# A change to a kernel

A Trainium2 kernel in raw Bass. Each change is traced through the code before it is run; then its result is given, and at the end why.

## The inputs

The reference program's inputs, by name, type and shape:

~~~text
x: float32 [16, 112, 256]
cond_1024: float32 [16, 256]
ctx_1024: float32 [16, 375, 256]
L0_xcond_attn1_wq: float32 [256, 1024]
L0_xcond_attn1_wk: float32 [256, 1024]
L0_xcond_attn1_wv: float32 [256, 1024]
L0_xcond_attn1_wo: float32 [1024, 256]
L0_xcond_attn1_bo: float32 [256]
L0_xcond_attn2_wq: float32 [256, 1024]
L0_xcond_attn2_wk: float32 [256, 1024]
L0_xcond_attn2_wv: float32 [256, 1024]
L0_xcond_attn2_wo: float32 [1024, 256]
L0_xcond_attn2_bo: float32 [256]
L0_xcond_ff_w1: float32 [256, 2048]
L0_xcond_ff_b1: float32 [2048]
L0_xcond_ff_w2: float32 [1024, 256]
L0_xcond_ff_b2: float32 [256]
L0_xcond_norm1_w: float32 [256, 512]
L0_xcond_norm1_b: float32 [512]
L0_xcond_norm2_w: float32 [256, 512]
L0_xcond_norm2_b: float32 [512]
L0_xcond_norm3_w: float32 [256, 512]
L0_xcond_norm3_b: float32 [512]
L0_ffn_router_w: float32 [256, 64]
L0_ffn_shared_gate_w: float32 [256, 128]
L0_ffn_shared_up_w: float32 [256, 128]
L0_ffn_shared_down_w: float32 [128, 256]
L0_ffn_expert_gate_k: float32 [64, 256, 128]
L0_ffn_expert_up_k: float32 [64, 256, 128]
L0_ffn_expert_down_k: float32 [64, 128, 256]
L1_xcond_ln1_w: float32 [256]
L1_xcond_ln1_b: float32 [256]
L1_xcond_ln2_w: float32 [256]
L1_xcond_ln2_b: float32 [256]
L1_xcond_Wq: float32 [1024, 256]
L1_xcond_Wkv: float32 [2048, 256]
L1_xcond_Wo: float32 [256, 1024]
L1_ffn_W1: float32 [8, 256, 1024]
L1_ffn_b1: float32 [8, 1024]
L1_ffn_W2: float32 [8, 1024, 256]
L1_ffn_b2: float32 [8, 256]
L1_ffn_Wr: float32 [256, 8]
L1_ffn_br: float32 [8]
~~~

## The kernel

This version passes the check below. Parts that the changes do not touch are left out, as marked.

~~~python
from contextlib import ExitStack
import concourse.bass as bass
from concourse import mybir
F32 = mybir.dt.float32
I32 = mybir.dt.int32
ALU = mybir.AluOpType
ACT = mybir.ActivationFunctionType
AXX = mybir.AxisListType.X
PE, DVE = mybir.EngineType.PE, mybir.EngineType.DVE
B, T, D = 16, 112, 256
S = 375
H, DH = 16, 64
INNER = H * DH
P = 128
DC = D // P
IC = INNER // P
SC = 125
NS = S // SC
KV = S + T
KC = 122
NK = 4
DFF = 1024
FC = DFF // P
EPS = 1e-5
QSCALE = 1.0 / 8.0
TOK = B * T
RSQRT_SEED = float(0x5F3759DF)
class Tally:
# ... lines 29 to 40 left out
    def enter(self, i, per):
        self.off += self.k
        if self.k:
            self.start, self.k = self.base + self.k, 0
        elif self.start is None:
            self.start = self.base
        self.per = per
        self.base = self.start + i * per
    def leave(self, turns):
        assert self.k == self.per, (self.k, self.per)
        self.base, self.k, self.off = self.start + turns * self.per, 0, self.off + self.k
        self.start = None
class Experts:
    def __init__(self, n, experts, topk, ring, wsize):
        self.n, self.E, self.K, self.R, self.wsize = n, experts, topk, ring, wsize
# ... lines 56 to 61 left out
        self.m2 = i % 2
        self.j = unroll * turn + i
def build(nc, a, out, stop=None):
    with ExitStack() as ctx:
        def sb(name, shape, dt=F32):
            return ctx.enter_context(nc.sbuf_tensor(name, shape, dt))
        def ps(name, shape):
            return ctx.enter_context(nc.psum_tensor(name, shape, F32))
        def sem(name):
            return ctx.enter_context(nc.semaphore(name))
        X = sb("X", [T, B, D])
        W = sb("W", [P, 22528])
        ident = sb("ident", [P, P])
        condT = sb("condT", [P, DC, B])
        cols = sb("cols", [P, 100])
# ... lines 77 to 83 left out
        v1 = sb("v1", [P, 1, INNER])
        qT2 = qT1
        kT2 = sb("kT2", [P, IC, KV])
        v2 = sb("v2", [SC, NK, INNER])
        ctxT = sb("ctxT", [P, DC, KV])
# ... lines 89 to 101 left out
        spreadL = norms[:].rearrange("t i (h d) -> t (i h) d", h=4)
        ctxr, ctxn = (v[0:SC].rearrange("p c n -> p (c n)")[:, 0:NS * D].rearrange("p (c d) -> p c d", c=NS)
                      for v in (kT1, v1))
        latn = R2
        affL = sb("affL", [P, 4, B])
        cst, cmv = sb("cst", [P, 4, 6]), sb("cmv", [P, 4, 2])
        cve, crt, cry = sb("cve", [P, 4]), sb("crt", [P, 4]), sb("cry", [P, 4])
        st, mv = sb("st", [P, B, 6]), sb("mv", [P, B, 2])
        ve, rt, ry = sb("ve", [P, B]), sb("rt", [P, B]), sb("ry", [P, B])
        L0E, L1E = Experts(0, 64, 8, 8, 768), Experts(1, 8, 1, 4, 5376)
        L1RUN = TOK // P + L1E.E - 1
        ones = sb("ones", [P, P])
        before = sb("before", [P, P])
# ... lines 115 to 150 left out
        ids = sb("ids", [P, L0E.NBLK], I32)
        idc = sb("idc", [P, 4], I32)
        st8 = sb("st8", [T, 2, 8], I32)
# ... lines 154 to 159 stand in the diff
        ysb = flat[:, 2304:3328].rearrange("p (u d) -> p u d", u=4)
        shw = W[:, 14336:15104]
# ... lines 162 to 166 left out
        psG = ps("psG", [P, 4, 512])
        psT = ps("psT", [P, 2, 512])
        psO = ps("psO", [P, 2, 512])
# ... lines 170 to 174 left out
        wqL, wkvL, woL = wview(0, 2, 1024), wview(2048, 2, 2048), wview(6144, 8, 256)
        NB, FB = 0, 12
        LN1W, LN1B, LN2W, LN2B = 28, 30, 32, 34
# ... lines 178 to 185 left out
        act_full, act_evac = sem("act_full"), sem("act_evac")
        dve_full, dve_evac = sem("dve_full"), sem("dve_evac")
# ... lines 188 to 192 left out
        dve_step, pool_step = sem("dve_step"), sem("pool_step")
# ... lines 194 to 196 left out
        wL_in, ctxr_in = sem("wL_in"), sem("ctxr_in")
        ctx_stats, lat_stats, lat_ready = sem("ctx_stats"), sem("lat_stats"), sem("lat_ready")
        x3_done = sem("x3_done")
        sh_in = sem("sh_in")
        def wait_apart(eng, s, value):
            value = value if isinstance(value, int) else eng.snap(eng.to_reg(value))
            eng.wait_ge(consts, 1)
            eng.wait_ge(s, value)
        def inverse_root(engine, chain, y, var, t, v):
            chain(engine.tensor_scalar(v, var, EPS, None, ALU.add))
            chain(engine.tensor_scalar(y.bitcast(I32), v.bitcast(I32), -0.5, RSQRT_SEED, ALU.mult, ALU.add))
            for _ in range(3):
                chain(engine.tensor_tensor(t, y, y, ALU.mult))
                chain(engine.tensor_tensor(t, t, v, ALU.mult))
                chain(engine.tensor_scalar(t, t, -0.5, 1.5, ALU.mult, ALU.add))
                chain(engine.tensor_tensor(y, y, t, ALU.mult))
        def inverse_root_column(engine, note, chain, y, var, t, v):
            for i in range(1, 3):
                note(engine.tensor_scalar(v[:, i:i + 1], var, EPS, 64.0 / 4 ** i, ALU.add, ALU.mult))
            chain(engine.tensor_scalar(v[:, 0:1], var, EPS, 64.0, ALU.add, ALU.mult))
            chain(engine.tensor_scalar(y.bitcast(I32), v[:, 0:1].bitcast(I32), -0.5, RSQRT_SEED - 2.0 ** 31, ALU.mult,
                                       ALU.add))
            for i in range(3):
                chain(engine.tensor_scalar(t, y, y, v[:, i:i + 1], ALU.mult, ALU.mult))
                chain(engine.tensor_scalar(y, t, -3.0, y, ALU.add, ALU.mult))
# ... lines 222 to 287 left out
        ACTL_JOBS, DVEL_JOBS = 10, 11
# ... lines 289 to 292 left out
        S0, S1 = Signals(0, L0E.R), Signals(1, L1E.R)
        hd = nc.dram_tensor("normed_rows", (TOK, D), F32, kind="Internal").ap()
# ... lines 295 to 304 left out
        def _(sp):
# ... lines 306 to 323 left out
            sp.dma_start(ctxT[:, :, 0:S], a["ctxT"][0].rearrange("(c p) s -> p c s", p=P)).then_inc(ctx_in, 16)
# ... lines 325 to 333 left out
            def store_rows(r):
                sp.wait_ge(S0.normed, r + 1)
                sp.dma_start(hd.rearrange("(b t) d -> b t d", t=T)[bass.ds(r, 1)].rearrange("o t d -> (o t) d"),
                             hrow[:]).then_inc(S0.h_stored, 16)
            def next_context(b):
                sp.wait_ge(dve_evac, JOBS_BEFORE + DVE_JOBS * b + V2_JOB)
                sp.dma_start(ctxT[:, :, 0:S],
                             a["ctxT"][bass.ds(b + 1, 1)].rearrange("o (c p) s -> p (o c) s", p=P)).then_inc(ctx_in, 16)
            next_context(0)
            with sp.Fori(1, B - 1) as b:
                store_rows(b - 1)
# ... lines 345 to 350 stand in the diff
                sp.wait_ge(s.tables, 1)
                def weights(turn, i, wait):
                    rank = l.R * turn + i
                    if wait:
                        last = sp.value_load(lrow[0:1, bass.ds(rank - l.R, 1)], min_val=0, max_val=l.NBLK)
                        sp.wait_ge(s.y_full, last + 1)
                    e = sp.value_load(rrow[0:1, bass.ds(rank, 1)], min_val=0, max_val=l.E - 1)
                    dst = W[:, RING + i * l.wsize:RING + (i + 1) * l.wsize]
                    sp.dma_start(dst, a["ew0"][bass.ds(e, 1)].rearrange("o p n -> (o p) n")).then_inc(s.ring_in[i], 16)
# ... lines 360 to 379 left out
            def experts1(l, s):
# ... lines 381 to 388 left out
                for e in range(4, l.E):
                    last = sp.value_load(lrow[0:1, e - 4:e - 3], min_val=0, max_val=l.NBLK)
                    sp.wait_ge(s.y_done, last + 1)
                    weights1(e)
                    if e > 4:
                        arrived1(e - 1)
                arrived1(l.E - 1)
# ... lines 396 to 402 stand in the diff
            weights1(1)
            def context_of(b):
                sp.wait_ge(lat_ready, b)
                sp.dma_start(ctxr[:], a["ctx"][bass.ds(b, 1)].rearrange("o (c p) d -> p (o c) d", p=SC)).then_inc(ctxr_in, 16)
            def store_rows1(r):
# ... lines 408 to 413 stand in the diff
                context_of(b)
                store_rows1(b - 3)
# ... lines 416 to 419 left out
            for g in range(0, B, 4):
                sp.wait_ge(S1.combined, g + 4)
                sp.dma_start(out[g:g + 4].rearrange("b t d -> t b d"), X[:, g:g + 4, :]).then_inc(out_done, 16)
            sp.wait_ge(out_done, 16 * B // 4)
        @block.gpsimd
        def _(pool):
            nc.gpsimd.memset(ident[:], 0.0).then_inc(consts, 1)
# ... lines 427 to 441 left out
            def chain(ins):
                ins.then_inc(pool_step, 1)
                wait_apart(pool, pool_step, step.next())
            def note(ins):
                ins.then_inc(pool_step, 1)
                step.next()
            def norm1(b):
                one = bass.ds(b, 1)
                xb = X[:, one, :].rearrange("t o d -> t (o d)")
                chain(nc.gpsimd.tensor_tensor(xs, xb, mu1[:, one].broadcast_to([T, D]), ALU.subtract))
                chain(nc.gpsimd.tensor_tensor(xn, xs, rs1[:, one].broadcast_to([T, D]), ALU.mult))
                nc.gpsimd.tensor_tensor(xnb, xn, rows[:, 0, :], ALU.add)
                nc.gpsimd.tensor_tensor(hn1, xn, rs2[:, one].broadcast_to([T, D]), ALU.mult).then_inc(hn1_ready, 1)
            pool.wait_ge(small_in, 96)
# ... lines 456 to 461 stand in the diff
                nc.gpsimd.tensor_copy(mur[:, bass.ds(r, 1)], mv[0:T, 1, 0:1])
                nc.gpsimd.tensor_copy(rsr[:, bass.ds(r, 1)], ry[0:T, 1:2])
                wait_apart(pool, S0.h_stored, 16 * r + 16)
                chain(nc.gpsimd.tensor_tensor(hrow[:], X[:, bass.ds(r, 1), :].rearrange("t o d -> t (o d)"),
                                              mv[0:T, 1, 0:1].broadcast_to([T, D]), ALU.subtract))
                nc.gpsimd.tensor_tensor(hrow[:], hrow[:], ry[0:T, 1:2].broadcast_to([T, D]), ALU.mult).then_inc(S0.normed, 1)
# ... lines 468 to 476 left out
            def batch(b, first, last):
                if not first:
                    normalise_tile(b - 1)
                wait_apart(pool, dve_evac, JOBS_BEFORE + DVE_JOBS * b + R1_JOB)
# ... lines 481 to 485 left out
                wait_apart(pool, dve_evac, JOBS_BEFORE + DVE_JOBS * b + R2_JOB - 2 * last)
# ... lines 487 to 489 left out
                if not first:
                    wait_apart(pool, S0.scat_a, 16 * L0E.K * b)
            pool.wait_ge(S0.table_filled, 16 * TABLE[0] // P)
            batch(0, True, False)
            with pool.Fori(1, B - 1) as b:
                step.enter(b - 1, 14)
                batch(b, False, False)
# ... lines 497 to 502 stand in the diff
            rows0 = table[0].rearrange("(n p) o -> n (p o)", p=P)
            for i, n in enumerate((P, L0E.NBLK - P)):
                nc.gpsimd.indirect_dma_start(
                    out=idrow[0:n, i, :], out_offset=None, in_=rows0,
                    in_offset=bass.IndirectOffsetOnAxis(ap=gcol[0:n, i:i + 1], axis=0)).then_inc(S0.idrow_in, 16)
            def gathers1(l, s):
                for j in range(L1RUN):
                    if j >= 4:
                        pool.wait_ge(s.xT_full, j - 3)
                    nc.gpsimd.indirect_dma_start(
                        out=xg[:, j % 4, :], out_offset=None, in_=hd,
                        in_offset=bass.IndirectOffsetOnAxis(ap=ids[:, j:j + 1], axis=0)).then_inc(s.xg_in[j % 4], 16)
            def gathers0(l, s):
                for j in range(l.NBLK):
# ... lines 517 to 523 stand in the diff
                pool.wait_ge(s.ids_in, 1)
                if l.n == 0:
# ... lines 526 to 529 left out
                for i in range(4):
                    pool.wait_ge(s.y_stored[i], 16 * len(range(i, run, 4)) + 16)
            def fetch0(b, reuse):
# ... lines 533 to 537 left out
                for k in range(L0E.K):
                    nc.gpsimd.indirect_dma_start(
                        out=yk[:, k, :], out_offset=None, in_=ydram[0],
                        in_offset=bass.IndirectOffsetOnAxis(ap=st8[:, 0, k:k + 1], axis=0)).then_inc(S0.yk_in[0], 16)
            def fetch1():
                pool.wait_ge(S1.slots_ok, B + 1)
                for b in range(B):
# ... lines 545 to 556 stand in the diff
                inverse_root_column(nc.gpsimd, note, chain, r1, var, rt[0:T, 0:1], ve[0:T, 0:3])
                chain(nc.gpsimd.tensor_tensor(left, var, r1, ALU.mult))
                chain(nc.gpsimd.tensor_tensor(left, left, r1, ALU.mult))
                xb = X[:, bass.ds(b, 1), :].rearrange("t o d -> t (o d)")
                nc.gpsimd.tensor_tensor(latn[:], xb, cmv[0:T, 3, 0:1].broadcast_to([T, D]), ALU.subtract)
                inverse_root_column(nc.gpsimd, note, chain, r2, left, rt[0:T, 0:1], ve[0:T, 0:3])
                chain(nc.gpsimd.tensor_tensor(ry[0:T, 2:3], r1, r2, ALU.mult))
                nc.gpsimd.tensor_tensor(latn[:], latn[:], ry[0:T, 2:3].broadcast_to([T, D]), ALU.mult).then_inc(lat_ready, 1)
            def normalise1(r, reuse=True):
# ... lines 566 to 571 left out
                nc.gpsimd.tensor_tensor(hrow[:], hrow[:], ry[0:T, 1:2].broadcast_to([T, D]), ALU.mult).then_inc(S1.normed, 1)
            def scatter1(r, reuse=True):
# ... lines 574 to 576 left out
                nc.gpsimd.tensor_copy(st8[:, 1, 0:1], sloti[:, bass.ds(r, 1), 1:2].rearrange("t o k -> t (o k)"))
                chain(nc.gpsimd.tensor_copy(stt[:, 1:2], tok[:, bass.ds(r, 1)]))
# ... lines 579 to 590 stand in the diff
                if routed:
                    scatter1(b - 3, routed > 1)
                context_rows(b + 1)
# ... lines 594 to 612 left out
        def _(pe):
            act, dve = Tally(), Tally()
            unit, outs, sums = Tally(), Tally(), Tally()
            ca, cd = Tally(), Tally()
            def bank_for_act():
                n = act.next()
                if not (isinstance(n, int) and n <= 2):
                    pe.wait_ge(act_evac, n - 2)
                return psG[:, act.turn, :]
            def bank_for_dve():
                n = dve.next()
                if not (isinstance(n, int) and n <= 2):
                    pe.wait_ge(dve_evac, n - 2)
                return psG[:, 2 + dve.turn, :]
            def evacuated():
                pe.wait_ge(act_evac, act.now())
                pe.wait_ge(dve_evac, dve.now())
# ... lines 630 to 674 left out
            def attention(qT, kT, v, keys, size, spread, banks={}, fill=None):
# ... lines 676 to 720 left out
            def project_T(wt, hT, n0, nchunks, bank):
                for j in range(nchunks):
                    for c in range(DC):
                        mm = nc.tensor.matmul(bank[:, j * T:(j + 1) * T], wt[:, c, n0 + j * P:n0 + (j + 1) * P],
                                              hT[:, c, :], start=(c == 0), stop=(c == DC - 1))
                return mm
            def keys_T(wt, n0, j, src, n, bank):
                for c in range(DC):
                    mm = nc.tensor.matmul(bank[:, 0:n], wt[:, c, n0 + j * P:n0 + (j + 1) * P], src[:, c, 0:n],
                                          start=(c == 0), stop=(c == DC - 1))
                return mm
# ... lines 732 to 783 left out
            first = True
# ... lines 785 to 792 left out
            first = False
# ... lines 794 to 968 left out
            def tables1():
# ... lines 970 to 984 left out
                nc.tensor.transpose(psO[:, 1, 0:NB_], idrowf[0:NB_, 0, :], ident[0:NB_, 0:NB_]).then_inc(S0.idT_full, 1)
# ... lines 986 to 992 left out
            def blocks0(l, s):
# ... lines 994 to 997 left out
                def weights(c, rank):
                    return W[:, bass.ds(RING + (rank % l.R) * l.wsize + 256 * c, 256)]
                def step(turn, i, lo, hi=0):
                    j = At(turn, i, UNROLL)
# ... lines 1002 to 1008 stand in the diff
                    if lo >= 1 and hi < 2:
                        rank = rank_at(i - 1, l)
# ... lines 1011 to 1017 stand in the diff
                    if lo >= 2 and hi < 3:
                        pe.wait_ge(s.h_done, j.j + 1)
                        nc.tensor.transpose(psT[:, j.m2, 0:P], hh[:, j.m2, :], ident[:]).then_inc(s.hT_full, 1)
                    j = At(turn, i - 3, UNROLL)
                    if lo >= 3:
                        pe.wait_ge(s.hT_done, j.j + 1)
                        if not (isinstance(j.j, int) and j.j < 2):
                            pe.wait_ge(s.y_done, j.j - 1)
# ... lines 1026 to 1036 left out
            def blocks1(l, s):
                pe.wait_ge(s.tables, 1)
                pe.sem_inc(s.y_full, 1)
                def step(turn, i, lo, hi=0):
# ... lines 1041 to 1054 left out
                    if lo >= 1 and hi < 2:
                        rank = rank_at((i - 1) % 4, l)
# ... lines 1057 to 1102 left out
            def transpose_kv(b):
                pe.wait_ge(lat_ready, b + 1)
                for c in range(DC):
                    bank = bank_for_act() if c == 0 else bank_for_dve()
                    for i in range(NS):
                        nc.tensor.transpose(bank[:, i * SC:(i + 1) * SC], ctxn[:, i, c * P:(c + 1) * P],
                                            ident[0:SC, 0:SC])
                    nc.tensor.transpose(bank[:, S:KV], latn[:, c * P:(c + 1) * P],
                                        ident[0:T, 0:T]).then_inc(act_full if c == 0 else dve_full, 1)
            def keysL():
                for j in range(IC):
                    if j % 2 == 0:
                        keys_T(wkvL, 0, j, ctxT, KV, bank_for_act()).then_inc(act_full, 1)
                    else:
                        keys_T(wkvL, 0, j, ctxT, KV, bank_for_dve()).then_inc(dve_full, 1)
            def valuesL(c):
                k0, kn = chunks(KV, KC)[c]
                values(wkvL, INNER, ctxT, k0, kn, 0, bank_for_act()).then_inc(act_full, 1)
                values(wkvL, INNER, ctxT, k0, kn, 1, bank_for_dve()).then_inc(dve_full, 1)
            def queriesL():
                lat = ctxT[:, :, S:KV]
                project_T(wqL, lat, 0, 4, bank_for_act()).then_inc(act_full, 1)
                project_T(wqL, lat, 512, 4, bank_for_dve()).then_inc(dve_full, 1)
            def rest_L(r=None):
                valuesL(1)
                queriesL()
                if r is not None:
                    tile_logits1(r)
                valuesL(2)
# ... lines 1132 to 1144 stand in the diff
                else:
                    banks = held(0, 0)
                if routed:
# ... lines 1148 to 1153 stand in the diff
                project_out(woL, oT, IC)
                if routed:
                    tile_T1(b - 1)
                if more:
# ... lines 1158 to 1184 left out
        def _(act):
            jobs, unit, scaled = Tally(), Tally(), Tally()
            def filled(alone=False):
                wait_apart(act, act_full, jobs.next())
                return psG[:, 0 if alone else jobs.turn, :]
# ... lines 1190 to 1198 left out
            def attention(keys, size):
                nb = len(chunks(keys, size))
                u0 = unit.now()
                def exp(s, i):
                    act.wait_ge(max_ready, u0 + 2 * s + i + 1)
                    h = 2 * s + i
                    nc.scalar.activation(probs[:, 2 * (s % 2) + i, 0:keys], psG[0:T, score_banks(s)[i], 0:keys], ACT.Exp,
                                         bias=nmax[:, h:h + 1], accum_out=rsum[:, h:h + 1]).then_inc(probs_ready, 1)
# ... lines 1207 to 1218 left out
            def copy4(dst, scale=None):
                bank = filled()
                kw = {"scale": scale} if scale else {}
                nc.scalar.activation(dst, bank[:, 0:4 * T].rearrange("p (j t) -> p j t", j=4), ACT.Copy,
                                     **kw).then_inc(act_evac, 1)
            def affine(hT, n, b):
                bank = filled()
                for c in range(DC):
                    e = nc.scalar.activation(hT[:, c, :], bank[:, c * T:(c + 1) * T], ACT.Identity,
                                             bias=aff[:, 4 * n + 2 + c, bass.ds(b, 1)],
                                             scale=aff[:, 4 * n + c, bass.ds(b, 1)])
# ... lines 1230 to 1249 left out
            def batch(b, begin, last):
# ... lines 1251 to 1277 left out
                for half in range(2):
                    bank = filled()
                    for j in range(4):
                        f = 4 * half + j
                        e = nc.scalar.activation(gel[:, f, :], bank[:, j * T:(j + 1) * T], ACT.Gelu,
                                                 bias=cols[:, FB + FC + f:FB + FC + f + 1])
                    e.then_inc(act_evac, 1)
# ... lines 1285 to 1294 left out
            def shared():
                s = S0
                for b in range(1, B + 2):
# ... lines 1298 to 1301 left out
                    if b - 2 >= 0:
                        act.wait_ge(s.sh_hT, b - 1)
                        nc.scalar.activation(hhT[:, b % 2, 0:T], psG[:, 3, 0:T], ACT.Copy).then_inc(s.sh_hTc, 1)
            def route(l, s):
                act.wait_ge(s.scores_ok, 1)
# ... lines 1307 to 1313 stand in the diff
                def step(turn, i, lo, hi=0):
                    j = At(turn, i - 1)
                    if lo >= 1 and hi < 2:
                        act.wait_ge(s.gu_full, j.j + 1)
                        nc.scalar.activation(sg[:, j.m2, :], psG[:, 2 + j.m2, 0:P], ACT.Silu).then_inc(s.sg_done, 1)
                    j = At(turn, i - 3)
# ... lines 1320 to 1326 stand in the diff
                    step(0, i, i)
                with act.Fori(1, l.NBLK // 4) as turn:
# ... lines 1329 to 1332 left out
            def blocks1(l, s):
                for i in range(4):
                    act.sem_inc(s.y_stored[i], 16)
                def step(turn, i, lo, hi=0):
                    j = At(turn, i - 2)
                    if lo >= 2:
                        act.wait_ge(s.hT_full, 2 * j.j + 1)
                        nc.scalar.activation(h1T[:, 0:512], psG[:, 2, :], ACT.Copy).then_inc(s.hT_done, 1)
# ... lines 1341 to 1350 left out
                    if lo >= 2:
                        act.wait_ge(s.y_full, j.j + 2)
                        act.wait_ge(s.y_stored[j.m], 16 * j.turn + 16)
                        act.wait_ge(s.y_done, j.j + 2)
# ... lines 1355 to 1364 left out
            def copy_kv(b):
                bank = filled()
                nc.scalar.activation(ctxT[:, 0, 0:S], bank[:, 0:S], ACT.Identity, bias=cols[:, LN1B:LN1B + 1],
                                     scale=cols[:, LN1W:LN1W + 1])
# ... lines 1369 to 1378 stand in the diff
                nc.scalar.activation(v2[0:kn, c, 0:512], bank[0:kn, :], ACT.Copy).then_inc(act_evac, 1)
            def values_queriesL():
                valuesL(0)
                valuesL(1)
# ... lines 1383 to 1406 stand in the diff
            blocks1(L1E, S1)
        @block.vector
        def _(dve):
            jobs, unit, step, halves, gels = Tally(), Tally(), Tally(), Tally(), Tally()
            def chain(ins):
                ins.then_inc(dve_step, 1)
                wait_apart(dve, dve_step, step.next())
            def note(ins):
                ins.then_inc(dve_step, 1)
                step.next()
            def filled(alone=False):
                dve.wait_ge(dve_full, jobs.next())
                return psG[:, 2 if alone else 2 + jobs.turn, :]
# ... lines 1420 to 1467 left out
            def scaled_outputs():
                for g in range(2):
                    done = halves.next()
# ... lines 1471 to 1491 left out
            def attention(keys, size, spread, between=None):
# ... lines 1493 to 1512 left out
            def copy4(dst, scale=None):
                bank = filled()
                src = bank[:, 0:4 * T].rearrange("p (j t) -> p j t", j=4)
                if scale:
                    nc.vector.tensor_scalar(dst, src, scale, None, ALU.mult).then_inc(dve_evac, 1)
                else:
                    nc.vector.tensor_copy(dst, src).then_inc(dve_evac, 1)
# ... lines 1520 to 1563 left out
            def slots(r, i):
# ... lines 1565 to 1579 left out
                if i == 10:
                    settled()
                    note(nc.vector.reciprocal(wsum[:], wsum[:]))
                if i == 12:
# ... lines 1584 to 1589 stand in the diff
                keys2(5, True)
                if not begin:
# ... lines 1592 to 1614 left out
                nc.vector.tensor_tensor(R1[:], bank[0:T, 0:D], xnb, ALU.add).then_inc(dve_evac, 1)
# ... lines 1616 to 1639 left out
                for half in range(2):
                    bank = filled()
                    dve.wait_ge(act_evac, gels.next())
# ... lines 1643 to 1646 left out
                    e.then_inc(dve_evac, 1)
# ... lines 1648 to 1651 left out
                nc.vector.tensor_tensor(X[:, bass.ds(b, 1), :].rearrange("t o d -> t (o d)"), bank[0:T, 0:D], R2b[:],
                                        ALU.add).then_inc(dve_evac, 1)
# ... lines 1654 to 1663 left out
            for t in (jobs, unit, step, halves):
                t.leave(B - 2)
            gels.base, gels.k = JOBS_BEFORE + ACT_JOBS * (B - 1) + 8, 0
# ... lines 1667 to 1672 stand in the diff
                chain(nc.vector.tensor_scalar(ecoli[0:E, :], ecoli[0:E, :], 7, None, ALU.arith_shift_right))
                chain(nc.vector.tensor_copy(ecol[0:E, 1:2], ecoli[0:E, :]))
# ... lines 1675 to 1709 left out
            def compact(b, i):
# ... lines 1711 to 1715 left out
                note(nc.vector.scalar_tensor_tensor(repr_[:], iotaf[0:T, 0:64], tofr[:, i:i + 1], shift[:],
                                                    ALU.is_equal, ALU.mult, accum_out=slofr[:, i:i + 1]))
# ... lines 1718 to 1731 stand in the diff
                for b in range(B):
                    nc.vector.tensor_scalar(hall[:, b, :], X[:, b, :], mur[:, b:b + 1], rsr[:, b:b + 1], ALU.subtract,
                                            ALU.mult).then_inc(s.sh_rows, 1)
                for b in range(B + 3):
# ... lines 1736 to 1747 left out
                    if b == IDS_AT - 1:
                        dve.wait_ge(s.idrow_in, 32)
                        nc.vector.tensor_copy(idrowf[:, 0, :], idrow[:, 0, :])
                        nc.vector.tensor_copy(idrowf[0:L0E.NBLK - P, 1, :], idrow[0:L0E.NBLK - P, 1, :]).then_inc(s.idrow_ok, 1)
                    if b == IDS_AT:
# ... lines 1753 to 1760 stand in the diff
                dve.wait_ge(s.sh_done, B)
            def tile_T1(r):
# ... lines 1763 to 1788 left out
            def tables1():
# ... lines 1790 to 1807 left out
                nc.vector.memset(rt[:, 4:5], 0.0).then_inc(s.scores_ok, 1)
# ... lines 1809 to 1816 left out
                nc.vector.tensor_copy(ids[:, 0:NB_], psO[:, 1, 0:NB_]).then_inc(s.ids_in, 1)
# ... lines 1818 to 1821 left out
            def blocks0(l, s):
                def step(turn, i, lo, hi=0):
# ... lines 1824 to 1830 stand in the diff
                        dve.wait_ge(s.hT_full, j.j + 1)
                        nc.vector.tensor_copy(hhT[:, j.m2, :], psT[:, j.m2, 0:P]).then_inc(s.hT_done, 1)
# ... lines 1833 to 1844 left out
            def blocks1(l, s):
                dve.sem_inc(s.y_done, 1)
                ranks = [dve.alloc_register(f"rank_of_rows{i}") for i in range(4)]
                def bias(i, at, n):
                    rank = dve.snap(ranks[i % 4], min_val=0, max_val=l.E - 1)
                    return W[:, bass.ds((rank + 2) % 4 * l.wsize + at, n)]
                def step(turn, i, lo, hi=0):
# ... lines 1852 to 1870 left out
                    if lo >= 2:
                        dve.wait_ge(s.y_full, j.j + 2)
                        dve.wait_ge(s.y_stored[j.m], 16 * j.turn + 16)
                        nc.vector.tensor_tensor(ysb[:, j.m, :], psO[:, j.m2, 0:D], bias(i - 2, 5120, 256),
                                                ALU.add).then_inc(s.y_done, 1)
# ... lines 1876 to 1883 left out
            def add_rows(b, k):
                if k == 0:
                    wait_apart(dve, S0.yk_in[0], 16 * L0E.K * (b + 1))
                else:
                    wait_apart(dve, dve_step, step.now())
                xb = X[:, bass.ds(b, 1), :].rearrange("t o d -> t (o d)")
                e = nc.vector.scalar_tensor_tensor(xb, yk[:, k, :],
                                                   wgt[:, bass.ds(b, 1), k:k + 1].rearrange("t o k -> t (o k)"),
                                                   xb, ALU.mult, ALU.add)
                if k < L0E.K - 1:
                    e.then_inc(dve_step, 1)
                    step.next()
                else:
                    e.then_inc(S0.combined, 1)
            def combine1():
                for b in range(B):
                    dve.wait_ge(S1.yk_in[b // 4], 64)
# ... lines 1901 to 1907 stand in the diff
                xb = X[:, bass.ds(b, 1), :].rearrange("t o d -> t (o d)")
                wait_apart(dve, S0.combined, b + 1)
                chain(nc.vector.bn_stats(cst[0:T, 3, :], xb))
                nc.vector.bn_aggr(cmv[0:T, 3, :], cst[0:T, 3, :]).then_inc(lat_stats, 1)
            def context_piece(b, s):
                if s in (4, 6, 8):
                    if s == 4:
                        dve.wait_ge(ctxr_in, 16 * b + 16)
                    c = (s - 4) // 2
                    note(nc.vector.bn_stats(cst[0:SC, c, :], ctxr[:, c, :]))
                if s == 10:
                    settled()
                    for c in range(NS):
                        e = nc.vector.bn_aggr(cmv[0:SC, c, :], cst[0:SC, c, :])
                    e.then_inc(ctx_stats, 1)
# ... lines 1923 to 1931 left out
            def copy_kv(b):
                bank = filled()
                nc.vector.tensor_scalar(ctxT[:, 1, 0:S], bank[:, 0:S], cols[:, LN1W + 1:LN1W + 2],
# ... lines 1935 to 1944 stand in the diff
                kn = chunks(KV, KC)[c][1]
                bank = filled()
                nc.vector.tensor_copy(v2[0:kn, c, 512:1024], bank[0:kn, :]).then_inc(dve_evac, 1)
            def rest_L(r=None):
                valuesL(1)
                copy4(qT2[:, 4:8, :], QSCALE)
                if r is not None:
                    choose1(r)
# ... lines 1953 to 1973 stand in the diff
                    valuesL(0)
                    if behind:
                        behind(4)
                bank = filled()
                xb = X[:, bass.ds(b, 1), :].rearrange("t o d -> t (o d)")
                nc.vector.tensor_tensor(xb, bank[0:T, 0:D], xb, ALU.add).then_inc(dve_evac, 1)
                wait_apart(dve, dve_evac, jobs.now())
# ... lines 1981 to 1984 left out
                nc.vector.bn_aggr(mv[0:T, 1, :], st[0:T, 1, :]).then_inc(S0.measured, 1)
# ... lines 1986 to 2055 left out
~~~

## The check

Each version is built for the chip and then run in the instruction-level simulator with its race detector on. The run must end, and the outputs must be finite and agree with the reference within bounds. A version can fail by a data race, a semaphore race, a deadlock, NaN or inf, wrong values, a read of memory that it has not written, or a refusal by the build. The simulator fills memory that was never written with NaN and refuses most reads of bytes that still belong to an earlier tile.

## Change 1, to the kernel above

~~~diff
--- before.py
+++ after.py
@@ -154,6 +154,9 @@
         stt = sb("stt", [T, 2], I32)
         xg = flat[:, 0:1024].rearrange("p (u d) -> p u d", u=4)
         xT = flat[:, 1024:1536].rearrange("p (u c t) -> p u c t", u=2, c=DC)
+        xg0 = W[:, 15104:16128].rearrange("p (u d) -> p u d", u=4)
+        xT0 = W[:, 16128:16640].rearrange("p (u c t) -> p u c t", u=2, c=DC)
+        ysb0 = W[:, 21504:22528].rearrange("p (u d) -> p u d", u=4)
         sg = mlp[:, 1024:1280].rearrange("p (u i) -> p u i", u=2)
         hh = mlp[:, 1280:1536].rearrange("p (u i) -> p u i", u=2)
         hhT = mlp[:, 1536:1792].rearrange("p (u i) -> p u i", u=2)
@@ -345,6 +348,7 @@
                 next_context(b)
             store_rows(B - 2)
             sp.wait_ge(dve_evac, BLOCK1_JOBS)
+            sp.dma_start(ctxr[:], a["ctx"][0].rearrange("(c p) d -> p c d", p=SC)).then_inc(ctxr_in, 16)
             sp.dma_start(shw, a["shw"]).then_inc(sh_in, 16)
             store_rows(B - 1)
             def experts0(l, s):
@@ -396,7 +400,6 @@
             sp.dma_start(wqL, a["wqL"].rearrange("(c p) n -> p c n", p=P)).then_inc(wL_in, 16)
             sp.dma_start(wkvL, a["wkvL"].rearrange("(c p) n -> p c n", p=P)).then_inc(wL_in, 16)
             sp.dma_start(woL, a["woL"].rearrange("(c p) n -> p c n", p=P)).then_inc(wL_in, 16)
-            sp.dma_start(ctxr[:], a["ctx"][0].rearrange("(c p) d -> p c d", p=SC)).then_inc(ctxr_in, 16)
             experts0(L0E, S0)
             sp.wait_ge(S0.y_full, L0E.NBLK + 1)
             weights1(0)
@@ -408,6 +411,7 @@
                 sp.wait_ge(S1.normed, r + 1)
                 sp.dma_start(hd.rearrange("(b t) d -> b t d", t=T)[bass.ds(r, 1)].rearrange("o t d -> (o t) d"),
                              hrow[:]).then_inc(S1.h_stored, 16)
+            sp.wait_ge(S0.normed, B + 1)
             context_of(1)
             context_of(2)
             with sp.Fori(3, B) as b:
@@ -456,6 +460,14 @@
             pool.wait_ge(x_in, 16)
             pool.wait_ge(stats_done, 1)
             norm1(0)
+            def context_rows(b, done=None):
+                wait_apart(pool, ctx_stats, b + 1)
+                inverse_root(nc.gpsimd, chain, cry[:, 0:NS], cmv[:, 0:NS, 1], crt[:, 0:NS], cve[:, 0:NS])
+                for c in range(NS):
+                    e = nc.gpsimd.tensor_scalar(ctxn[:, c, :], ctxr[:, c, :], cmv[0:SC, c, 0:1], cry[0:SC, c:c + 1],
+                                            ALU.subtract, ALU.mult)
+                    if done and c == NS - 1:
+                        e.then_inc(done, 1)
             def normalise_tile(r):
                 wait_apart(pool, S0.measured, r + 1)
                 inverse_root_column(nc.gpsimd, note, chain, ry[0:T, 1:2], mv[0:T, 1, 1:2], rt[0:T, 1:2], ve[0:T, 4:7])
@@ -497,6 +509,7 @@
             step.leave(B - 2)
             batch(B - 1, False, True)
             normalise_tile(B - 1)
+            context_rows(0, S0.normed)
             scatter_tile(B - 1)
             pool.wait_ge(S0.tables, 1)
             pool.wait_ge(S0.scat_a, 16 * L0E.K * B)
@@ -517,7 +530,7 @@
                     if j >= 4:
                         pool.wait_ge(s.xT_full, j - 3)
                     nc.gpsimd.indirect_dma_start(
-                        out=xg[:, j % 4, :], out_offset=None, in_=hd,
+                        out=xg0[:, j % 4, :], out_offset=None, in_=hd,
                         in_offset=bass.IndirectOffsetOnAxis(ap=ids[:, j:j + 1], axis=0)).then_inc(s.xg_in[j % 4], 16)
             def experts(l, s):
                 pool.wait_ge(s.h_stored, 16 * B + (16 if l.n == 0 else 0))
@@ -545,12 +558,6 @@
                     nc.gpsimd.indirect_dma_start(
                         out=hall[:, b, :], out_offset=None, in_=ydram[1],
                         in_offset=bass.IndirectOffsetOnAxis(ap=sloti[:, b, 0:1], axis=0)).then_inc(S1.yk_in[b // 4], 16)
-            def context_rows(b):
-                wait_apart(pool, ctx_stats, b + 1)
-                inverse_root(nc.gpsimd, chain, cry[:, 0:NS], cmv[:, 0:NS, 1], crt[:, 0:NS], cve[:, 0:NS])
-                for c in range(NS):
-                    nc.gpsimd.tensor_scalar(ctxn[:, c, :], ctxr[:, c, :], cmv[0:SC, c, 0:1], cry[0:SC, c:c + 1],
-                                            ALU.subtract, ALU.mult)
             def latents(b):
                 wait_apart(pool, lat_stats, b + 1)
                 var, r1, r2, left = cmv[0:T, 3, 1:2], ry[0:T, 3:4], ry[0:T, 1:2], ry[0:T, 0:1]
@@ -579,12 +586,12 @@
                 nc.gpsimd.indirect_dma_start(
                     out=table[1], out_offset=bass.IndirectOffsetOnAxis(ap=st8[:, 1, 0:1], axis=0),
                     in_=stt[:, 1:2], in_offset=None).then_inc(S1.scat_a, 16)
-            context_rows(0)
             experts(L0E, S0)
             pool.wait_ge(S1.table_filled, 16)
             fetch0(0, False)
             def batchL(b, turned, routed):
-                latents(b)
+                if not isinstance(b, int) or b:
+                    latents(b)
                 fetch0(b + 1, True)
                 if turned:
                     normalise1(b - 2, turned > 1)
@@ -1002,7 +1009,7 @@
                     if hi < 1:
                         pe.wait_ge(s.xg_in[j.m], 16 * (j.turn + 1))
                         for c in range(DC):
-                            mm = nc.tensor.transpose(psG[:, j.m2, c * P:(c + 1) * P], xg[:, j.m, c * P:(c + 1) * P],
+                            mm = nc.tensor.transpose(psG[:, j.m2, c * P:(c + 1) * P], xg0[:, j.m, c * P:(c + 1) * P],
                                                      ident[:])
                         mm.then_inc(s.xT_full, 1)
                     j = At(turn, i - 1, UNROLL)
@@ -1011,7 +1018,7 @@
                         pe.wait_ge(s.xT_done, j.j + 1)
                         pe.wait_ge(s.loaded, rank + 1)
                         for c in range(DC):
-                            mm = nc.tensor.matmul(psG[:, 2 + j.m2, 0:256], xT[:, j.m2, c, :], weights(c, rank),
+                            mm = nc.tensor.matmul(psG[:, 2 + j.m2, 0:256], xT0[:, j.m2, c, :], weights(c, rank),
                                                   start=(c == 0), stop=(c == DC - 1))
                         mm.then_inc(s.gu_full, 1)
                     j = At(turn, i - 2, UNROLL)
@@ -1132,13 +1139,34 @@
                 valuesL(3)
                 if r is not None:
                     tile_ranks1(r)
+            def transpose_context(b):
+                pe.wait_ge(S0.normed, B + b + 1)
+                for c in range(DC):
+                    bank = bank_for_act() if c == 0 else bank_for_dve()
+                    for i in range(NS):
+                        mm = nc.tensor.transpose(bank[:, i * SC:(i + 1) * SC], ctxn[:, i, c * P:(c + 1) * P],
+                                                 ident[0:SC, 0:SC])
+                    mm.then_inc(act_full if c == 0 else dve_full, 1)
+            def transpose_latents(b):
+                pe.wait_ge(lat_ready, b + 1)
+                for c in range(DC):
+                    bank = bank_for_act() if c == 0 else bank_for_dve()
+                    nc.tensor.transpose(bank[:, 0:T], latn[:, c * P:(c + 1) * P],
+                                        ident[0:T, 0:T]).then_inc(act_full if c == 0 else dve_full, 1)
             pe.wait_ge(wL_in, 48)
-            transpose_kv(0)
+            transpose_context(0)
             evacuated()
-            keysL()
-            valuesL(0)
-            rest_L()
-            transpose_kv(1)
+            for j in range(0, IC, 2):
+                keys_T(wkvL, 0, j, ctxT, S, bank_for_act()).then_inc(act_full, 1)
+                keys_T(wkvL, 0, j + 1, ctxT, S, bank_for_dve()).then_inc(dve_full, 1)
+            for c in range(NK - 1):
+                valuesL(c)
+            transpose_latents(0)
+            evacuated()
+            queriesL()
+            project_T(wkvL, ctxT[:, :, S:KV], 0, 4, bank_for_act()).then_inc(act_full, 1)
+            project_T(wkvL, ctxT[:, :, S:KV], 512, 4, bank_for_dve()).then_inc(dve_full, 1)
+            valuesL(NK - 1)
             def batchL(b, more, more2, routed=True):
                 if more:
                     banks = held(2, 2)
@@ -1148,6 +1176,9 @@
                     banks["T"] = (S0.ranks_read, B + b - 1)
                 attention(qT2, kT2, v2, KV, KC, spreadL, banks)
                 dve.skip()
+                if not routed:
+                    transpose_kv(1)
+                    evacuated()
                 if more:
                     keysL()
                     valuesL(0)
@@ -1307,7 +1338,7 @@
                 nc.scalar.activation(off1, off1, ACT.Exp).then_inc(s.exps, 1)
             def store(l, s, j):
                 act.dma_start(ydram[l.n].rearrange("(j p) d -> j p d", p=P)[bass.ds(j.j, 1)].rearrange("o p d -> (o p) d"),
-                              ysb[:, j.m, :]).then_inc(s.y_stored[j.m], 16)
+                              (ysb if l.n else ysb0)[:, j.m, :]).then_inc(s.y_stored[j.m], 16)
             def blocks0(l, s):
                 for i in range(4):
                     act.sem_inc(s.y_stored[i], 16)
@@ -1320,7 +1351,7 @@
                     if lo >= 3:
                         act.wait_ge(s.y_full, j.j + 2)
                         act.wait_ge(s.y_stored[j.m], 16 * j.turn + 16)
-                        nc.scalar.activation(ysb[:, j.m, :], psO[:, j.m2, 0:D], ACT.Copy).then_inc(s.y_done, 1)
+                        nc.scalar.activation(ysb0[:, j.m, :], psO[:, j.m2, 0:D], ACT.Copy).then_inc(s.y_done, 1)
                         act.wait_ge(s.y_done, j.j + 1)
                         store(l, s, j)
                 for i in range(4):
@@ -1369,10 +1400,18 @@
                 nc.scalar.activation(ctxT[:, 0, S:KV], bank[:, S:KV], ACT.Identity,
                                      bias=affL[:, 2, bass.ds(b, 1)],
                                      scale=affL[:, 0, bass.ds(b, 1)]).then_inc(act_evac, 1)
-            def keysL():
+            def copy_context():
+                bank = filled()
+                nc.scalar.activation(ctxT[:, 0, 0:S], bank[:, 0:S], ACT.Identity, bias=cols[:, LN1B:LN1B + 1],
+                                     scale=cols[:, LN1W:LN1W + 1]).then_inc(act_evac, 1)
+            def copy_latents(b):
+                bank = filled()
+                nc.scalar.activation(ctxT[:, 0, S:KV], bank[:, 0:T], ACT.Identity, bias=affL[:, 2, b:b + 1],
+                                     scale=affL[:, 0, b:b + 1]).then_inc(act_evac, 1)
+            def keysL(n=KV):
                 for j in range(0, IC, 2):
                     bank = filled()
-                    nc.scalar.activation(kT2[:, j, :], bank[:, 0:KV], ACT.Copy).then_inc(act_evac, 1)
+                    nc.scalar.activation(kT2[:, j, 0:n], bank[:, 0:n], ACT.Copy).then_inc(act_evac, 1)
             def valuesL(c):
                 kn = chunks(KV, KC)[c][1]
                 bank = filled()
@@ -1383,24 +1422,31 @@
                 copy4(qT2[:, 0:4, :], QSCALE)
                 valuesL(2)
                 valuesL(3)
-            copy_kv(0)
-            keysL()
-            values_queriesL()
-            copy_kv(1)
-            def batchL(b, more, more2):
+            copy_context()
+            keysL(S)
+            for c in range(NK - 1):
+                valuesL(c)
+            copy_latents(0)
+            copy4(qT2[:, 0:4, :], QSCALE)
+            copy4(kT2[:, 0:4, S:KV])
+            valuesL(NK - 1)
+            def batchL(b, more, more2, first=False):
                 attention(KV, KC)
+                if first:
+                    copy_kv(1)
                 if more:
                     keysL()
                     values_queriesL()
                 if more2:
                     copy_kv(b + 2)
-            with act.Fori(0, B - 2) as b:
-                jobs.enter(b, ACTL_JOBS)
-                unit.enter(b, 16)
-                scaled.enter(b, 2)
+            batchL(0, True, True, True)
+            with act.Fori(1, B - 2) as b:
+                jobs.enter(b - 1, ACTL_JOBS)
+                unit.enter(b - 1, 16)
+                scaled.enter(b - 1, 2)
                 batchL(b, True, True)
             for t in (jobs, unit, scaled):
-                t.leave(B - 2)
+                t.leave(B - 3)
             batchL(B - 2, True, False)
             batchL(B - 1, False, False)
             route(L1E, S1)
@@ -1584,6 +1630,14 @@
                     settled()
                     nc.vector.tensor_scalar(wgt[:, bass.ds(r, 1), :].rearrange("t o k -> t (o k)"), topr[:], wsum[:],
                                             None, ALU.mult)
+            def measure_context(b):
+                dve.wait_ge(ctxr_in, 16 * b + 16)
+                for c in range(NS):
+                    e = nc.vector.bn_stats(cst[0:SC, c, :], ctxr[:, c, :])
+                chain(e)
+                for c in range(NS):
+                    e = nc.vector.bn_aggr(cmv[0:SC, c, :], cst[0:SC, c, :])
+                e.then_inc(ctx_stats, 1)
             def batch(b, begin, last):
                 self_max(0)
                 self_max(1)
@@ -1667,6 +1721,8 @@
             batch(B - 1, False, True)
             for i in range(2):
                 measure_tile(B - 1, i)
+            chain(nc.vector.memset(cmv[:], 0.0))
+            measure_context(0)
             def blocks_of_experts(s, E):
                 dve.wait_ge(s.counts_full, 1)
                 chain(nc.vector.tensor_scalar(ecoli[0:E, :], psG[0:E, 0, 0:1], float(P - 1), None, ALU.add))
@@ -1718,14 +1774,6 @@
                 if i == 7:
                     settled()
                     nc.vector.tensor_tensor(sl, sl, slofr[:], ALU.add).then_inc(S0.compact, 1)
-            def measure_context(b):
-                dve.wait_ge(ctxr_in, 16 * b + 16)
-                for c in range(NS):
-                    e = nc.vector.bn_stats(cst[0:SC, c, :], ctxr[:, c, :])
-                chain(e)
-                for c in range(NS):
-                    e = nc.vector.bn_aggr(cmv[0:SC, c, :], cst[0:SC, c, :])
-                e.then_inc(ctx_stats, 1)
             def shared():
                 s = S0
                 dve.wait_ge(s.normed, B)
@@ -1753,8 +1801,6 @@
                         dve.wait_ge(s.idT_full, 1)
                         nc.vector.tensor_copy(ids[:, 0:P], psO[:, 0, 0:P])
                         nc.vector.tensor_copy(ids[:, P:L0E.NBLK], psO[:, 1, 0:L0E.NBLK - P]).then_inc(s.ids_in, 1)
-                    if b == 3:
-                        measure_context(0)
                     if 2 <= b < 14:
                         for i in (2 * (b - 2), 2 * (b - 2) + 1):
                             compact(i // 8, i % 8)
@@ -1824,7 +1870,7 @@
                     j = At(turn, i)
                     if hi < 1:
                         dve.wait_ge(s.xT_full, j.j + 1)
-                        nc.vector.tensor_copy(xT[:, j.m2], psG[:, j.m2, 0:DC * P].rearrange(
+                        nc.vector.tensor_copy(xT0[:, j.m2], psG[:, j.m2, 0:DC * P].rearrange(
                             "p (c t) -> p c t", c=DC)).then_inc(s.xT_done, 1)
                     j = At(turn, i - 2)
                     if lo >= 2 and hi < 3:
@@ -1901,7 +1947,6 @@
                     nc.vector.scalar_tensor_tensor(X[:, b, :], hall[:, b, :], wgt[:, b, 0:1], X[:, b, :], ALU.mult,
                                                    ALU.add).then_inc(S1.combined, 1)
             tables0()
-            chain(nc.vector.memset(cmv[:], 0.0))
             shared()
             blocks0(L0E, S0)
             def measure_latents(b):
@@ -1935,10 +1980,27 @@
                                         cols[:, LN1B + 1:LN1B + 2], ALU.mult, ALU.add)
                 nc.vector.tensor_scalar(ctxT[:, 1, S:KV], bank[:, S:KV], affL[:, 1, bass.ds(b, 1)],
                                         affL[:, 3, bass.ds(b, 1)], ALU.mult, ALU.add).then_inc(dve_evac, 1)
-            def keysL(behind=None):
+            def copy_context():
+                bank = filled()
+                nc.vector.tensor_scalar(ctxT[:, 1, 0:S], bank[:, 0:S], cols[:, LN1W + 1:LN1W + 2],
+                                        cols[:, LN1B + 1:LN1B + 2], ALU.mult, ALU.add).then_inc(dve_evac, 1)
+            def copy_latents(b):
+                bank = filled()
+                nc.vector.tensor_scalar(ctxT[:, 1, S:KV], bank[:, 0:T], affL[:, 1, b:b + 1], affL[:, 3, b:b + 1],
+                                        ALU.mult, ALU.add).then_inc(dve_evac, 1)
+            def latents0():
+                wait_apart(dve, lat_stats, 1)
+                var, r1, r2, left = cmv[0:T, 3, 1:2], ry[0:T, 3:4], ry[0:T, 1:2], ry[0:T, 0:1]
+                inverse_root_column(nc.vector, note, chain, r1, var, rt[0:T, 0:1], ve[0:T, 0:3])
+                chain(nc.vector.tensor_scalar(left, var, r1, r1, ALU.mult, ALU.mult))
+                inverse_root_column(nc.vector, note, chain, r2, left, rt[0:T, 0:1], ve[0:T, 0:3])
+                chain(nc.vector.tensor_tensor(ry[0:T, 2:3], r1, r2, ALU.mult))
+                nc.vector.tensor_scalar(latn[:], X[:, 0, :], cmv[0:T, 3, 0:1], ry[0:T, 2:3], ALU.subtract,
+                                        ALU.mult).then_inc(lat_ready, 1)
+            def keysL(behind=None, n=KV):
                 for j in range(1, IC, 2):
                     bank = filled()
-                    nc.vector.tensor_copy(kT2[:, j, :], bank[:, 0:KV]).then_inc(dve_evac, 1)
+                    nc.vector.tensor_copy(kT2[:, j, 0:n], bank[:, 0:n]).then_inc(dve_evac, 1)
                     if behind:
                         behind(j // 2)
             def valuesL(c):
@@ -1953,21 +2015,32 @@
                 valuesL(2)
                 valuesL(3)
             chain(nc.vector.memset(cum1, 0.0))
-            for k in range(L0E.K):
+            copy_context()
+            keysL(None, S)
+            for k in range(4):
+                add_rows(0, k)
+            valuesL(0)
+            for k in range(4, L0E.K):
                 add_rows(0, k)
             measure_latents(0)
-            copy_kv(0)
-            keysL()
+            latents0()
+            valuesL(1)
+            valuesL(2)
+            copy_latents(0)
+            copy4(qT2[:, 4:8, :], QSCALE)
+            copy4(kT2[:, 4:8, S:KV])
+            valuesL(NK - 1)
             for k in range(L0E.K):
                 add_rows(1, k)
             measure_latents(1)
             measure_context(1)
-            valuesL(0)
-            rest_L()
-            copy_kv(1)
             def batchL(b, more, more2, more3, turned=True):
-                attention(KV, KC, spreadL, (lambda s: context_piece(b + 2, s)) if more2 else None)
+                attention(KV, KC, spreadL, (lambda s: context_piece(b + 2, s)) if more2 and turned else None)
                 jobs.skip()
+                if not turned:
+                    copy_kv(1)
+                    for s in range(4, 11):
+                        context_piece(2, s)
                 if more:
                     behind = (lambda i: ahead(b + 2, more3, i)) if more2 else None
                     keysL(behind)
~~~

### Trace

1. Hunks in order.
- New views xg0 = W[:, 15104:16128], xT0 = W[:, 16128:16640], ysb0 = W[:, 21504:22528].
- SP: the ctxr load of context 0 moves up, behind `sp.wait_ge(dve_evac, BLOCK1_JOBS)`; the old one goes; `sp.wait_ge(S0.normed, B + 1)` stands before `context_of(1)`.
- Pool: context_rows gains `done` and runs after `normalise_tile(B - 1)`, incrementing S0.normed to 17; latents(0) is dropped.
- Pool gathers0, PE transposes and matmuls, DVE copies and ACT stores use xg0, xT0, ysb0.
- PE prologue: context transposes, keys over S columns, values 0..2, latents, queries, latent keys, values 3; transpose_kv(1) goes into batch 0.
- ACT and DVE prologues follow; the ACT loop starts at 1.
- DVE: measure_context(0) and the cmv memset move before tables; latents0 is new; context_piece(2) follows copy_kv(1) in batch 0.

2. Do the new W views overlap live weights? wqL, wkvL, woL fill 0..8192. The layer 0 ring is 8*768 = 6144 columns and shw is 14336..15104, which fits a ring at 8192..14336; RING itself is left out. Layer 1 slots are 5376 wide, at (rank + 2) % 4: expert 0 at 10752..16128, expert 1 at 16128..21504. These cover xg0 and xT0. `sp.wait_ge(S0.y_full, L0E.NBLK + 1)` precedes weights1(0), so every PE read of xg0 and xT0 is over, and the gathers and copies feeding those reads with them. ysb0 starts at 21504, exactly past the ring, so the ACT stores still in flight are untouched. Any other alias in W above 15104 is in left-out lines.

3. Why ysb had to move, and is it complete? DVE and ACT now write kT2, and ACT writes v2, before the rows of layer 0 are known to be stored. All layer 0 users are renamed: gather, transpose, copy, matmul, activation and `(ysb if l.n else ysb0)`. Layer 1 keeps flat.

4. Early context 0. Could DVE block on ctxr_in? SP issues the DMA after dve_evac reaches BLOCK1_JOBS, which DVE reaches without it, and before `store_rows(B - 1)`. DVE waits ctxr_in 16, runs bn_stats, chains, and increments ctx_stats to 1. Pool waits ctx_stats 1 after normalise_tile(B-1), which needs S0.measured 16, given by DVE beforehand. There is no cycle. cmv is memset under chain before measure_context(0), so rows 125..127, read by `cmv[:, 0:NS, 1]`, are written. ctxr lies in kT1 and ctxn in v1, both inputs of batch 15's attention, whose results DVE has evacuated. Any other aliases of theirs would be in left-out lines.

5. Is S0.normed sound? Waits for 16 (DVE shared, SP store_rows(15)) are met by Pool's tile increments; 17 comes only from context_rows(0). `pe.wait_ge(S0.normed, B + b + 1)` with b = 0 asks 17. All increments come from Pool in one order.

6. Reuse of ctxr. context_of(1) waits lat_ready 1, now from DVE latents0, which says nothing about Pool's reads. The new wait for 17 supplies that. context_of(2) waits lat_ready 2, given by Pool latents(1) after context_rows(1).

7. Reuse of ctxn. context_rows(1) needs ctx_stats 2, from DVE after copy_context, whose dve_full is posted by the last context transpose. The Trainium skill states that matmuls complete in program order, so the c = 0 transposes are over too. context_rows(2) needs ctx_stats 3, from context_piece(2), now after copy_kv(1): again after the transposes. Had it stayed inside attention it would have raced; `if more2 and turned` prevents that.

8. Reuse of latn, ry, ve, rt. Pool latents(1) waits lat_stats 2; DVE posts that after copy_latents(0) and after latents0. The Trainium skill gives VectorE a strict FIFO, so latents0's reads and its latn write precede. Does latents0 collide with Pool's use of ry[1:2] in normalise_tile(15)? DVE waited normed 16 in shared. lat_stats 3 comes from `ahead`, inside keysL after copy_kv(1). For lat_ready, count 1 is DVE's and count 2 cannot come before it, since lat_stats 2 follows.

9. Same-engine dependencies in latents0. inverse_root_column notes v columns 1 and 2, then chains column 0, and that wait covers all three. Each later step is chained, `left` and ry[2:3] too. The last op reads X[:, 0, :] after measure_latents waited combined 1. Two pointer scalars are both fp32, so they have the same dtype, as the Trainium skill requires. The negative seed gives y < 0, and three factors (t - 3) turn it positive.

10. Coverage of ctxT, kT2, v2. Context transposes fill 3*125 = 375 columns; both copies read 0:375. Keys write kT2[:, j, 0:375]. Values 0..2 read rows 0..366, within 375. After copy_latents, `evacuated()` waits both engines; queries and latent keys use 4*112 = 448 columns of a bank. project_T from 0 gives chunks 0..3 to ACT's copy4 into kT2[:, 0:4, S:KV]; from 512 gives 4..7 to DVE. valuesL(3) reads rows 366..487. The whole of kT2 is written, and v2 for all 487 rows.

11. Counts. PE act jobs: 1 + 4 + 3 + 1 + 1 + 1 + 1 = 12; ACT: the same 12, in the same order. PE dve jobs 12; DVE: 1, 4, 1, 2, 1, 1, 1, 1 = 12, same order. Batch 0 on ACT: 1 + 4 + 5 + 1 = 11, so the loop starts at 23, odd as the old 11 + 10 = 21, and 10 per turn keeps the bank. ACT trips run 1..13, 13 trips, `leave(B - 3)` = 13; b = 1 uses enter(0), b = 7 enter(6), b = 13 enter(12). On PE and DVE skip stands before the transpose_kv(1) / copy_kv(1) pair alike.

12. Is batch 0's attention safe with `banks = held(2, 2)`? Before it stood values 3 and transpose_kv; now the last two jobs per engine are latent keys and values 3. held and the score bank table are left out. If each score bank waits for the evacuation of the job that held it, a first score in an ACT bank waits at least for ACT job 11, the latent keys 0..3; chunks 4..7 come after DVE banks have been waited for. Values 3 is now the very last job, covered once both ACT and DVE banks are taken. The printed lines show no contradiction, but do not close this.

13. Cycle in batch 0? PE transpose_kv(1) waits lat_ready 2. Pool: fetch0(1) after combined 1, context_rows(1) with ctx_stats 2 from the DVE prologue and ctxr_in 32 from SP, then latents(1) with lat_stats 2. None needs batch 0's attention. DVE's context_piece(2) waits ctxr_in 48, which follows lat_ready 2. DVE add_rows(0) waits only for fetch0(0), which needs layer 0's stores, independent of PE's prologue. add_rows split around valuesL(0) keeps its step counts. It closes.

14. Weighing. No fault follows from printed lines. The riskiest new access is the ctxr overwrite by context_of(1), closed by `sp.wait_ge(S0.normed, B + 1)`; the ctxn reuse is closed by the moved context_piece calls. What remains open is the hidden `held` in batch 0 and any hidden aliases of W, kT1 and v1, which would show as a data race. The forecast is a pass.

Verdict before the run: it passes the check (chance of passing: 71 in 100).

### Result

The version passed the check. It also gave the right result on a Trainium2 chip.

## Why change 1 passed

A near version failed with a data race:

~~~text
RaceCondition: Single-core race (core 0)
READ(v1) without proper synchronization with prior op WRITE(v1) which is Pool instruction #790, but this READ is only synchronized with Pool instructions through #766.
Prior Instruction I-2118 :  PL TensorScalarPtr wait:S[pool_step]>=289 out=[dt.float32@v1_set:[[1024, 125], [1, 256]]] in=[dt.float32@kT1_set:[[896, 125], [1, 256]], dt.float32@cmv_set:[[8, 125], [1, 1]], dt.float32@cry_set:[[4, 125], [1, 1]]] op0=AluOpType.subtract reverse0=False op1=AluOpType.mult reverse1=False apply_transpose=False is_tensor_scalar_addr=False is_scalar_tensor_tensor=False is_tensor_tensor_scan=False negate_second_output=False 
[cut]
~~~

From that version to this one:

~~~diff
--- before.py
+++ after.py
@@ -2036,8 +2036,10 @@
             measure_context(1)
             def batchL(b, more, more2, more3, turned=True):
-                attention(KV, KC, spreadL, (lambda s: context_piece(b + 2, s)) if more2 else None)
+                attention(KV, KC, spreadL, (lambda s: context_piece(b + 2, s)) if more2 and turned else None)
                 jobs.skip()
                 if not turned:
                     copy_kv(1)
+                    for s in range(4, 11):
+                        context_piece(2, s)
                 if more:
                     behind = (lambda i: ahead(b + 2, more3, i)) if more2 else None
~~~

The easiest place to break was `ctxn`, a view of `v1`. The change moves `transpose_kv(1)` from PE's prologue into batch 0, behind `attention(...)`. Pool rewrites `ctxn` for context 2 in `context_rows(2)`, after `wait_apart(pool, ctx_stats, b + 1)` with the value 3. So ctx_stats 3 must not come before PE has transposed context 1.

Here DVE gives it in `context_piece(2, s)` behind `copy_kv(1)`. That copy first waits for the `dve_full` which PE's c = 1 transposes post. The c = 0 transposes are earlier; the Trainium skill says matmuls complete in program order.

In the near version `if more2` let batch 0's attention call `context_piece(2, s)`. SP loads context 2 at lat_ready 2, which also releases PE's transposes. DVE could then post ctx_stats 3 with those reads still ahead, and nothing ordered Pool's write against them. The message fits: I-2118 is a Pool subtract and multiply from `kT1`, `cmv` and `cry` into `v1` on 125 partitions, #790, while the READ is synchronized only through #766. The reader is not named; likely it is PE's transpose in `transpose_kv(1)`. The order rule comes from the code and the message.

Before the change, DVE's prologue `copy_kv(1)` stood ahead of `attention`, which protected the same lines.

The trace in hindsight. Step 7 decided it: it named the `ctxn` reuse and said that `context_piece(2)` inside attention "would have raced", as the near run shows.

Step 6 is false in saying that lat_ready 1 "says nothing about Pool's reads". DVE reaches `latents0()` only after `copy_context()`, which waits for PE's transposes, and PE waits for S0.normed 17, Pool's last context 0 increment. So `sp.wait_ge(S0.normed, B + 1)` restates an order already there, and step 14's choice of riskiest access rests on this.

The recounts hold: 12 prologue jobs on each side, 11 in ACT's batch 0, 13 loop trips.

Steps 2, 3, 4, 12 and 13 rested partly on left-out lines. The pass settles the doubts about `held` and the aliases for the checked run.

To carry over. When a read of a shared buffer is moved later, such as transposes moved behind attention, find the semaphore that lets another engine overwrite the buffer, and check that its increment still follows a wait on the moved read.
